# A change to a kernel

A Trainium2 kernel in raw Bass. Each change is traced through the code before it is run; then its result is given, and at the end why.

## The inputs

The reference program's inputs, by name, type and shape:

~~~text
L0_attn_x: float32 [1, 4096, 256]
L0_attn_w_in: float32 [512, 256]
L0_attn_b_in: float32 [512]
L0_attn_A: float32 [256, 64]
L0_attn_Bm: float32 [256, 64]
L0_attn_Cm: float32 [256, 64]
L0_attn_Dv: float32 [256]
L0_attn_w_out: float32 [256, 256]
L0_attn_b_out: float32 [256]
L0_attn_g_norm: float32 [256]
L0_ffn_wg: float32 [256, 8]
L0_ffn_w1: float32 [8, 256, 1024]
L0_ffn_b1: float32 [8, 1024]
L0_ffn_w2: float32 [8, 1024, 256]
L0_ffn_b2: float32 [8, 256]
L1_attn_Wq_down: float32 [256, 1024]
L1_attn_Wk_down: float32 [256, 1024]
L1_attn_Wv_down: float32 [256, 1024]
L1_attn_Wq_up_c: float32 [64, 8]
L1_attn_Wq_up_e: float32 [64, 8]
L1_attn_Wk_up_c: float32 [64, 8]
L1_attn_Wk_up_e: float32 [64, 8]
L1_attn_Wv_up: float32 [64, 16]
L1_attn_Wc: float32 [256, 256]
L1_ffn_input_ids: int32 [2, 128]
L1_ffn_gate_w: float32 [16, 256]
L1_ffn_gate_b: float32 [16]
L1_ffn_w13: float32 [16, 256, 256]
L1_ffn_w2: float32 [16, 256, 128]
L1_ffn_w13_s: float32 [256, 256]
L1_ffn_w2_s: float32 [256, 128]
~~~

## The kernel

This version passes the check below. Parts that the changes do not touch are left out, as marked.

~~~python
from contextlib import ExitStack
import concourse.bass as bass
from concourse import mybir
P = 128
ACT = mybir.ActivationFunctionType
ALU = mybir.AluOpType
AX = mybir.AxisListType
F32 = mybir.dt.float32
BF16 = mybir.dt.bfloat16
U32 = mybir.dt.uint32
F32R = mybir.dt.float32r
T = 4096
D = 256
# ... lines 14 to 17 left out
NT = T // P
NPAIR = TP // P
CH = 512
CHUNKS = 16
# ... lines 22 to 26 left out
JR, RR = 16, 8
X_RUNS = ((0, 8), (8, 16), (16, 24), (24, 32), (32, (WARM + LEN) // BX))
HELD = 32
E_MOE = 8
K_MOE = 2
HID = 1024
CAP = K_MOE * ((T + E_MOE - 1) // E_MOE)
# ... lines 34 to 41 left out
    def __init__(self, sem, base=0):
        self.sem, self.base, self.n = sem, base, 0
# ... lines 44 to 47 left out
def project_in(nc, k, a):
    with ExitStack() as ctx:
        sb, sem = k.sbuf(ctx), k.stage_sem
# ... lines 51 to 61 left out
        const_ready, squares, meansq, root, scaled = (sem(n) for n in (
# ... lines 63 to 71 left out
        ps = k.psum
# ... lines 73 to 109 left out
        def _(pool):
# ... lines 111 to 115 left out
            pool.affine_select(out=k.ident[:, :], in_=k.ident[:, :], compare_op=ALU.not_equal, fill=1.0,
                               base=0, pattern=[[-1, P]], channel_multiplier=1).then_inc(const_ready, 1)
# ... lines 118 to 204 left out
        def _(act):
            act.wait_ge(const_ready, 5)
            for c in range(NC):
# ... lines 208 to 215 left out
                act.activation(rms[:, c % 2, :], ps[:, c, :], ACT.Sqrt, bias=k.eps[:, 0:1], scale=1.0 / D).then_inc(root, 1)
# ... lines 217 to 241 left out
def load_x_rows(sp, k, a, blk):
    for j in range(JR):
        sp.dma_start(k.X[RR * j:RR * j + RR, blk % 2, :, j, :].bitcast(F32),
                     a["x_rows"][blk].rearrange("(m j) (r e) -> j r m e", j=JR, r=RR)[j]).then_inc(k.rows_in[blk % 2], 16)
def scan_chunks(nc, k, a):
# ... lines 247 to 254 left out
    with ExitStack() as ctx:
        sb, sem = k.sbuf(ctx), k.stage_sem
# ... lines 257 to 265 left out
        ps = k.psum
# ... lines 267 to 274 left out
        def _(sp):
            loaded = 0
            for blk in range(2, NBX):
# ... lines 278 to 287 left out
                if blk >= 12 and loaded < NG_LN:
# ... lines 289 to 296 left out
                    sp.dma_start(a["outbox"][loaded * 1024:(loaded + 1) * 1024, :].rearrange("(s p) c -> p s c", p=P),
                                 k.zeros[:, :].unsqueeze(1).to_broadcast([P, 8, D])).then_inc(k.outbox_zeroed, 16)
                    loaded += 1
        @block.tensor
        def _(pe):
            def products(t):
                blk, tl = t // BX, t % BX
                if tl == 0:
                    pe.wait_ge(k.rows_in[blk % 2], 16 * JR * (blk // 2 + 1))
                for g in range(G):
                    if t:
                        pe.wait_ge(h_ready, G * (t - 1) + g + 1)
                    for m in (2 * g, 2 * g + 1):
                        half = (m % 2) * JR * CHUNKS
# ... lines 311 to 332 left out
        def _(pool):
            for t in range(1, STEPS):
                for g, (d0, d1) in enumerate(pool_parts):
                    pool.wait_ge(h_ready, G * (t - 1) + g + 1)
                    pool.tensor_tensor(ha[:, d0:d1, :], state(t - 1, d0, d1),
                                       k.A2[:, d0:d1].unsqueeze(2).to_broadcast([P, d1 - d0, CHUNKS]), ALU.mult).then_inc(pool_ha, 1)
        @block.vector
        def _(dve):
            def decay(t):
                dve.wait_ge(h_ready, G * t)
                dve.tensor_tensor(ha[:, POOL_D:P, :], state(t - 1, POOL_D, P),
                                  ps[:, 0, POOL_D:P].unsqueeze(2).to_broadcast([P, P - POOL_D, CHUNKS]), ALU.mult).then_inc(dve_ha, 1)
            def add(t, g):
# ... lines 346 to 350 left out
                dve.tensor_tensor(u(g), u(g), ha[:, GD * g:GD * (g + 1), :], ALU.add).then_inc(u_ready, 1)
# ... lines 352 to 379 left out
            dve.tensor_tensor(diff.rearrange("p (d c) -> p d c", c=CHUNKS - 1), warm[:, :, 1:], state(STEPS - 1, 0, P)[:, :, 0:CHUNKS - 1],
                              ALU.not_equal).then_inc(compared, 1)
            turn_y(NBY - 1)
            dve.wait_ge(compared, 1)
            dve.tensor_reduce(count[:, :], diff, AX.X, ALU.add).then_inc(counted, 1)
# ... lines 385 to 410 left out
def scan_steps(nc, k, a):
    U = 8
    with ExitStack() as ctx:
        sb, sem = k.sbuf(ctx), k.stage_sem
# ... lines 415 to 424 left out
        def _(dve):
            dve.memset(h[:, (U - 1) % 2, :, :], 0.0).then_inc(zeroed, 1)
            dve.wait_ge(zeroed, 1)
            with dve.Fori(0, TP // U) as i:
                base = i * U
                dve.tensor_copy(xs[:, :, :], k.xpT[:, :, bass.ds(base + WARM, U)]).then_inc(x_slab, 1)
                dve.wait_ge(x_slab, i + 1)
                for t in range(U + 1):
                    if t < U:
                        if t > 0:
                            dve.wait_ge(h_ready, base + t)
                        dve.tensor_tensor(ha[:, t % 2, :, :], h[:, (t - 1) % 2, :, :], k.A[:, :, :], ALU.mult).then_inc(ha_ready, 1)
                        dve.wait_ge(ha_ready, base + t + 1)
# ... lines 438 to 441 left out
                    else:
                        dve.wait_ge(h_ready, base + U)
                    if t > 0:
                        for c in range(DH):
                            last = dve.tensor_tensor_reduce(out=junk[:, :], in0=h[:, (t - 1) % 2, c, :], in1=k.csum[:, c, :],
                                                            scale=1.0, scalar=0.0, op0=ALU.mult, op1=ALU.add,
                                                            accum_out=ys[:, c, t - 1:t])
                            last.then_inc(y_ready, 1)
                            dve.wait_ge(y_ready, (base + t - 1) * DH + c + 1)
# ... lines 451 to 467 left out
class Norm:
# ... lines 469 to 471 left out
    def stats(self, dve, g):
        k = self.k
        added, aggregated, _, _, _ = k.ln_sems
        for n in range(g * LNG, (g + 1) * LNG):
            dve.bn_stats(k.stats[:, n, :], k.stream[:, n, :]).then_inc(added, 1)
# ... lines 477 to 486 left out
    def apply(self, dve, g):
        k = self.k
        _, _, root, inv, normed = k.ln_sems
        dve.wait_ge(root, NT // LNG * self.turn + g + 1)
        dve.reciprocal(k.rstd[:, g * LNG:(g + 1) * LNG], k.rstd[:, g * LNG:(g + 1) * LNG]).then_inc(inv, 1)
        dve.wait_ge(inv, NT // LNG * self.turn + g + 1)
# ... lines 493 to 499 left out
def project_out(nc, k, a, fold):
    norm = Norm(k)
    assert CH == LNG * P
    with ExitStack() as ctx:
        sb, sem = k.sbuf(ctx), k.stage_sem
# ... lines 505 to 512 left out
        ps = k.psum
        block = ctx.enter_context(nc.Block())
        @block.sync
        def _(sp):
# ... lines 517 to 520 left out
            for g in range(NG_LN):
                rows = slice(g * LNG // 2, (g + 1) * LNG // 2)
                norm.wait(sp, g)
                sp.dma_start(a["inbox"][0:T, :].rearrange("(i p j) c -> p i (j c)", p=P, j=2)[:, rows, :],
                             k.stream[:, :, :].rearrange("p (i j) c -> p i (j c)", j=2)[:, rows, :]).then_inc(k.rows_out, 16)
        @block.gpsimd
        def _(pool):
            fold["zeros"](pool)
            pool.iota(counts[:, 0:P], pattern=[[1, P]], base=0, channel_multiplier=0).then_inc(counted, 1)
            pool.iota(counts[:, P:P + 2], pattern=[[1, 2]], base=0, channel_multiplier=2).then_inc(counted, 1)
# ... lines 531 to 534 left out
            for g in range(NG_LN):
                pool.wait_ge(k.x_in[g], 16)
                tiles = k.stream[:, g * LNG:(g + 1) * LNG, :]
                pool.tensor_tensor(tiles, tiles, bo[:, :].unsqueeze(1).to_broadcast([P, LNG, D]), ALU.add).then_inc(biased, 1)
        @block.vector
        def _(dve):
# ... lines 541 to 546 left out
            for i in range(NPAIR):
# ... lines 548 to 551 left out
                dve.tensor_tensor(pair, pair, ps[:, i % 4, 0:D].unsqueeze(1).to_broadcast([P, 2, D]), ALU.add).then_inc(added, 1)
# ... lines 553 to 619 left out
def make_indices(nc, k):
    with ExitStack() as loc:
# ... lines 622 to 625 left out
        def _(pool):
            pool.iota(iota_i[:, :], pattern=[[1, 16]], base=0, channel_multiplier=0).then_inc(made, 1)
            pool.memset(k.before[:, :], 1.0).then_inc(tri, 1)
            pool.wait_ge(tri, 1)
            pool.affine_select(out=k.before[:, :], in_=k.before[:, :], compare_op=ALU.is_ge, fill=0.0,
                               base=-1, pattern=[[1, P]], channel_multiplier=-1).then_inc(tri, 1)
# ... lines 632 to 635 left out
def route_tokens(nc, k, a, fold):
    with ExitStack() as ctx:
        sb, sem = k.sbuf(ctx), k.stage_sem
# ... lines 639 to 642 left out
        mask = sb("route_mask", [P, K_MOE, NT, E_MOE])
# ... lines 644 to 653 left out
        at = sb("route_at", [P, 2, NA], U32)
# ... lines 655 to 663 left out
        ps = k.psum
# ... lines 665 to 686 left out
        def _(act):
# ... lines 688 to 690 left out
            for i in range(4):
# ... lines 692 to 697 left out
                for j in range(2):
                    act.activation(who[:, some, 1, :].rearrange("p (i j) q -> p i j q", j=2)[:, :, j, :],
                                   in_tile[:, some, :].rearrange("p (i j) q -> p i j q", j=2)[:, :, j, :], ACT.Copy,
                                   scale=k.in_pair[:, j:j + 1]).then_inc(low_ready, 1)
            fold["scalar"](act)
        @block.vector
        def _(dve):
# ... lines 705 to 720 left out
            masked = sem("route_masked")
            last.then_inc(masked, 1)
            dve.wait_ge(masked, 1)
# ... lines 724 to 756 left out
            for i in range(4):
                some = slice(i * CHUNK, (i + 1) * CHUNK)
                dve.tensor_tensor(in_tile[:, some, :], k.lane[:, 0:NQ].unsqueeze(1).to_broadcast([P, CHUNK, NQ]),
                                  tile_of[:, some].unsqueeze(2).to_broadcast([P, CHUNK, NQ]), ALU.is_equal).then_inc(tiles_ready, 1)
            for i in range(4):
                some = slice(i * CHUNK, (i + 1) * CHUNK)
                dve.tensor_tensor(in_lane[:, some, :], k.lane[:, :].unsqueeze(1).to_broadcast([P, CHUNK, P]),
                                  lane_of[:, some].unsqueeze(2).to_broadcast([P, CHUNK, P]), ALU.is_equal).then_inc(lanes_ready, 1)
# ... lines 765 to 776 left out
def experts(nc, k, a):
    ST = CAP // P
# ... lines 779 to 783 left out
    with ExitStack() as ctx:
        sb, sem = k.sbuf(ctx), k.stage_sem
# ... lines 786 to 797 left out
        x_in = [sem(f"moe_x_in{g}") for g in range(ST // G)]
# ... lines 799 to 802 left out
        ps = k.psum
# ... lines 804 to 890 left out
        def _(dve):
# ... lines 892 to 902 left out
            def body(e, more):
# ... lines 904 to 912 left out
                for u in range(NY):
                    dve.wait_ge(summed, NY * e + u + 1)
                    dve.tensor_tensor(ye[:, 2 * u:2 * u + 2, :], ps[:, 6 + u % 2, :].rearrange("p (s d) -> p s d", s=2),
                                      b2[:, bass.ds(e, 1), :].to_broadcast([P, 2, D]), ALU.add).then_inc(saved, 1)
# ... lines 917 to 923 left out
        def _(pool):
# ... lines 925 to 938 left out
            for e in range(E_MOE):
# ... lines 940 to 944 left out
                if e >= 1:
                    pool.wait_ge(y_out, 16 * ST * e)
# ... lines 947 to 954 left out
            pool.wait_ge(y_out, 16 * ST * E_MOE)
NH = 16
HD = D // NH
HE = HD // 2
LAT = 64
NCH = T // CH
QT = CH // P
# ... lines 962 to 964 left out
MASKED = -1e30
def fold_weights(k, a, ctx):
    sb, sem = k.sbuf(ctx), k.sem
# ... lines 968 to 975 left out
    def load(sp):
# ... lines 977 to 979 left out
        for g in range(2):
            rows = slice(g * LAT, (g + 1) * LAT)
            for w, (c, e) in enumerate(((a["wq_up_c"], a["wq_up_e"]), (a["wk_up_c"], a["wk_up_e"]))):
                sp.dma_start(up[rows, w, g, 0:HE], c).then_inc(up_in, 16)
                sp.dma_start(up[rows, w, g, HE:HD], e).then_inc(up_in, 16)
# ... lines 985 to 1027 left out
def combine_and_project(nc, k, a):
# ... lines 1029 to 1034 left out
    with ExitStack() as ctx:
        sb, sem = k.sbuf(ctx), k.stage_sem
# ... lines 1037 to 1051 left out
        ps = k.psum
        def columns(part, i):
# ... lines 1054 to 1057 left out
        def bank(m, r, rot=0):
# ... lines 1059 to 1099 left out
        def _(pool):
# ... lines 1101 to 1104 left out
            pool.memset(k.v[:, :, :, HD:HD + 1], 1.0).then_inc(v_ones, 1)
# ... lines 1106 to 1111 left out
        def _(pe):
# ... lines 1113 to 1127 left out
            def plain(m):
# ... lines 1129 to 1132 left out
                project(ps[:, bank(m, PLAIN), :], k.wfold, 0, w, slice(c % XR * CH, (c % XR + 1) * CH)).then_inc(projected[PLAIN], 1)
            def rotated(m):
# ... lines 1135 to 1139 left out
                project(ps[:, bank(m, ROT, 1), :], k.wrot, 0, w, cols).then_inc(projected[ROT], 1)
# ... lines 1141 to 1162 left out
        def _(act):
# ... lines 1164 to 1176 left out
            def v_copy(m):
                act.wait_ge(v_done, m + 1)
                act.activation(k.v[:, 2 * m:2 * m + 2, :, 0:HD], ps[:, 6, :].rearrange("p (n e d) -> p n e d", n=2, d=HD), ACT.Copy).then_inc(v_copied, 1)
# ... lines 1180 to 1200 left out
        def _(dve):
            def add(n, c):
# ... lines 1203 to 1206 left out
                dve.scalar_tensor_tensor(k.stream[:, n, :], got[:, n // 2 % (R // 2), c, n % 2 * D:(n % 2 + 1) * D], k.gate[:, c, n:n + 1], k.stream[:, n, :],
                                         ALU.mult, ALU.add).then_inc(added if c else first, 1)
# ... lines 1209 to 1217 left out
            def rope(m):
# ... lines 1219 to 1224 left out
                dve.tensor_tensor(rest[:, m % 2, :], ps[:, bank(m, ROT), :], cos[:, c % 2, :], ALU.mult).then_inc(t1_ready, 1)
                dve.tensor_tensor(t2[:, m % 2, :], ps[:, bank(m, ROT, 1), :], sin[:, c % 2, :], ALU.mult).then_inc(t2_ready, 1)
                dve.wait_ge(t1_ready, m + 1)
                dve.wait_ge(t2_ready, m + 1)
                dve.tensor_tensor(rest[:, m % 2, :], rest[:, m % 2, :], t2[:, m % 2, :], ALU.add).then_inc(rotated, 1)
            def invert(g):
                _, _, root, inv, _ = k.ln_sems
                tiles = slice(g * LNG, (g + 1) * LNG)
                dve.wait_ge(root, NT // LNG * norm.turn + g + 1)
                dve.reciprocal(k.rstd[:, tiles], k.rstd[:, tiles]).then_inc(inv, 1)
                dve.wait_ge(inv, NT // LNG * norm.turn + g + 1)
# ... lines 1236 to 1253 left out
MIDDLE = ((0, 7), (1, 6), (2, 5), (3, 4))
RISING = ((0, 1), (2, 3), (4, 5), (6, 7))
NPH = NH // 2
NSEG = NPH * len(MIDDLE)
SEGMENTS = RISING + (NPH - 2) * MIDDLE + RISING[::-1]
RING_P = 6
GROUP = 1
WIDE_S = 2
RING_S = 2
S_BANKS = WIDE_S * RING_S
RING_ST = 7 - S_BANKS
SROWS = 3 * HD
MROWS = 2
HALF = CH // 2
def attention_units():
    units = [(n, qc, kt) for n in range(NSEG) for qc in SEGMENTS[n] for kt in range(QT * (qc + 1))]
    rows = [(n, x, i, m) for n in range(NSEG) for x, qc in enumerate(SEGMENTS[n])
            for i in range(QT * qc, QT * qc + QT) for m in range(qc + 1)]
    return units, rows
def heads_of_S(s):
    if WIDE_S == 2:
        return s, (0, 1)
    return s // 2, (s % 2,)
def bank_of_S(s, j):
    return 2 * (s % RING_S) + j if WIDE_S == 2 else s % RING_S
def head_of_T(t):
    return (t % 2) if WIDE_S == 2 else 1 - t % 2
# ... lines 1281 to 1287 stand in the diff
    pe, half, act, dve = 0, [0, 0], 0, 0
    st = av = s = turn = 0
    item, consumed, exped, maxed = 0, {}, {}, {}
    av_end, o_copied, folded, landed = {}, 0, {}, {}
    order_pe, order_dve, order_act = [], [], []
    to_act, to_dve = [], []
    def stream(start, j, columns, diag):
        begin = max(start, half[j])
        half[j] = begin + 30 + 0.42 * columns + (110 if diag else 0)
        return half[j] + LATENCY
    while True:
        while to_act or to_dve:
            queues = [(max(q[0][0], t), name) for q, t, name in ((to_act, act, "act"), (to_dve, dve, "dve")) if q]
            start, name = min(queues)
            if start >= pe:
                break
            ready, kind, x, cost = (to_act if name == "act" else to_dve).pop(0)
            end = start + cost
            if name == "act":
                act = end
# ... lines 1308 to 1314 stand in the diff
                else:
                    o_copied = end
            else:
                dve = end
                order_dve.append((kind, x))
                maxed[x] = end
                r, heads = heads_of_S(x)
                n = rows[r][0]
                if r == last_row[n] and heads[-1] == 1:
                    dve += CLOSE
                    order_dve.append(("MFIN", n))
                    folded[n] = dve
        can = []
        if st < n_t and GROUP * av > st // 2 - RING_P and (item < RING_ST or item - RING_ST in consumed):
            n = units[st // 2][0]
            if n in landed:
                ready = max(landed[n], consumed[item - RING_ST] + SEEN if item >= RING_ST else 0)
                can.append((max(pe, ready), act + sum(w[3] for w in to_act), "ST", st))
        last_exp = 2 * GROUP * (av + 1) - 1
        if last_exp < st and last_exp in exped:
            n, qc, kt = units[GROUP * av]
            if kt or not any(w[1] == "OCOPY" for w in to_act):
                ready = max(exped[last_exp], o_copied if kt == 0 else 0) + SEEN
                can.append((max(pe, ready, max(half)), pe + REACT - 300 * (st // 2 - GROUP * av - 2), "AV", av))
        if s < n_s and (s < RING_S or s - RING_S in maxed) and (st == n_t or rows[heads_of_S(s)[0]][0] <= units[st // 2][0] + 2):
            ready = maxed[s - RING_S] + SEEN if s >= RING_S else 0
            can.append((max(pe, ready), dve + sum(w[3] for w in to_dve), "S", s))
        if turn in folded and (item < RING_ST or (item - RING_ST) in consumed):
            ready = max(folded[turn], consumed[item - RING_ST] if item >= RING_ST else 0) + SEEN
            can.append((max(pe, ready), pe - 2000, "MTURN", turn))
        if not can:
            if not to_act and not to_dve:
                if landed and st < n_t and units[st // 2][0] not in landed:
                    raise ValueError("stuck")
                return order_pe, order_act, order_dve, max(pe, act, dve)
            pe = max(pe, min(max(q[0][0], t) for q, t in ((to_act, act), (to_dve, dve)) if q)) + 1
            continue
        soonest = min(c[0] for c in can)
        pending = [max(q[0][0], t) for q, t in ((to_act, act), (to_dve, dve)) if q]
        if pending and min(pending) < soonest:
            pe = max(pe, min(pending) + 1)
            continue
        start, _, kind, x = min((c for c in can if c[0] <= soonest + SOON), key=lambda c: c[1])
# ... lines 1358 to 1364 stand in the diff
            st += 1
        elif kind == "AV":
            pe = start + 60
            for n, qc, kt in units[GROUP * x:GROUP * (x + 1)]:
                pe += 2 * 0.91 * min(HALF, CH - max(0, kt - QT * qc) * P)
            half[:] = [pe, pe]
            av_end[x] = pe + 100
            av += 1
            if kt == QT * qc + QT - 1:
                to_act.append((pe + 300, "OCOPY", (n, SEGMENTS[n].index(qc)), 350))
        elif kind == "S":
            r, heads = heads_of_S(x)
# ... lines 1377 to 1386 stand in the diff
            half[:] = [pe, pe]
            to_act.append((pe + LATENCY, "MCOPY", (x, item), 250))
            item += 1
            turn += 1
        order_pe.append((kind, x))
def attention(nc, k, a):
    units, rows = attention_units()
    plan_pe, plan_act, plan_dve, _ = attention_plan()
    NU = len(units)
    SCALE = HD ** -0.5
    slots, item = {}, 0
    for kind, x in plan_pe:
        if kind == "ST":
            slots["ST", x] = item
            item += 1
# ... lines 1402 to 1407 stand in the diff
    last_row = {n: r for r, (n, x, i, m) in enumerate(rows)}
    s_before = {n: (last_row[n] + 1) * 2 // WIDE_S for n in range(NSEG)}
    chunk_of = {(n, x): 2 * n + x for n in range(NSEG) for x in range(2)}
    last_group = {(n, SEGMENTS[n].index(qc)): u // GROUP for u, (n, qc, kt) in enumerate(units)}
    with ExitStack() as ctx:
        sb, sem = k.sbuf(ctx), k.stage_sem
        q = sb("q_rows", [P, 2, T], F32R)
        kk = sb("k_rows", [P, 2, T], F32R)
        pt = sb("probs_T", [P, RING_P, 2, CH])
        oacc = sb("o_acc", [P, 3, HALF])
        mx = sb("row_max", [P, 4, 2, 2 * QT, NCH])
        m = sb("max_f", [P, 2, 2, 2 * QT])
        nm = sb("neg_max", [P, 2, P], F32R)
        mT = sb("neg_max_T", [32, 2, P], F32R)
# ... lines 1422 to 1430 stand in the diff
        m_out, m_in = sem("at_m_out"), sem("at_m_in")
        o_out, sums_in, inverted, inv_out, o_in, scaled = (sem("at_" + n) for n in (
            "o_out", "sums_in", "inverted", "inv_out", "o_in", "scaled"))
        qk_in = [sem(f"at_qk_in{b}") for b in range(2)]
        first_in = [sem(f"at_first_in{c}") for c in range(4)]
        ps = k.psum
        block = ctx.enter_context(nc.Block())
        def load_first(eng, dst, w, parts, c):
            cols = slice(2 * CH * c, 2 * CH * (c + 1))
            for j in range(2):
                for r, part in enumerate(parts):
                    at = 64 * j + r * HD
                    eng.dma_start(dst[at:at + HD, 0, cols].bitcast(F32),
                                  a["qk_rows"][w, part, j].rearrange("r x t -> (r x) t")[:, cols]).then_inc(first_in[c], 16)
        @block.sync
        def _(sp):
            def load(p):
                b = p % 2
                if p >= 2:
                    sp.wait_ge(st_done, slots["ST", 2 * first_unit[4 * (p - 1)] - 1] + 1)
                for j in range(2):
                    e = 2 * p + j
                    for dst, w, parts in ((q, 0, (HIGH, LOW, HIGH)), (kk, 1, (HIGH, HIGH, LOW))):
                        for r, part in enumerate(parts):
                            at = 64 * j + r * HD
                            sp.dma_start(dst[at:at + HD, b, :].bitcast(F32),
                                         a["qk_rows"][w, part, e].rearrange("r x t -> (r x) t")).then_inc(qk_in[b], 16)
            def maxima(n):
                p, (qa, qb) = n // 4, SEGMENTS[n]
                sp.wait_ge(taken, slots["MTURN", n] + 1)
                sp.dma_start(a["max_parts"][n % 4, :, :], mT[:, n % 2, :].bitcast(F32)).then_inc(m_out, 16)
                sp.wait_ge(m_out, 16 * (n + 1))
                if n:
                    sp.wait_ge(m_in, 32 * n)
                for j in range(2):
                    at = 64 * j + SROWS
                    sp.dma_start(q[at:at + MROWS, p % 2, :].bitcast(F32).rearrange("r (c t) -> r c t", t=CH)[:, qa:qb + 1:qb - qa, :],
                                 a["max_parts"][n % 4, 16 * j:16 * (j + 1), :].rearrange("(s c t) p -> s c (t p)", s=2, c=2)).then_inc(m_in, 16)
            for c in range(4):
                load_first(sp, q, 0, (HIGH, LOW, HIGH), c)
            for b in range(2):
                for j in range(2):
# ... lines 1473 to 1534 stand in the diff
                n, x, i, mm = rows[r]
                p, b = n // 4, n // 4 % 2
                if s == 0 or rows[heads_of_S(s - 1)[0]][0] != n:
                    if p == 0:
                        pe.wait_ge(first_in[n], 16 * 12)
                    elif n % 4 == 0:
                        pe.wait_ge(qk_in[b], 16 * 12 * ((p + 1) // 2))
# ... lines 1542 to 1557 stand in the diff
                n, qc, kt = units[u]
                b = n // 4 % 2
                at_item = slots["ST", t]
                if t == 0:
                    pe.wait_ge(ones_in, 64)
                if t == 2 * first_unit[n]:
                    pe.wait_ge(m_in, 32 * (n + 1))
                if at_item >= RING_ST:
# ... lines 1566 to 1584 stand in the diff
                    for j in range(2):
                        for half in range(2):
                            lo = max(0, max(0, kt - QT * qc) * P - HALF * half)
                            if lo < HALF:
                                at = 32 * (2 * j + half)
                                last = pe.matmul(ps[at:at + HD + 1, 7, lo:HALF], k.v[:, kt, 2 * (n // 4) + j, :],
                                                 pt[:, u % RING_P, j, HALF * half + lo:HALF * (half + 1)],
                                                 start=(kt == 0), stop=(kt == QT * qc + 1 + 2 * half))
                last.then_inc(av_done, 1)
            def turn(n):
                at_item = slots["MTURN", n]
                pe.wait_ge(m_ready, n + 1)
                if at_item >= RING_ST:
                    pe.wait_ge(taken, at_item + 1 - RING_ST)
                pe.transpose(ps[:, S_BANKS + at_item % RING_ST, 0:P], nm[:, n % 2, :].bitcast(F32), k.ident[:, :]).then_inc(st_done, 1)
# ... lines 1600 to 1609 left out
        def _(act):
            for c in range(4):
                load_first(act, kk, 1, (HIGH, HIGH, LOW), c)
            for kind, x in plan_act:
                if kind == "EXP":
                    t, at_item = x
                    u, j = t // 2, head_of_T(t)
                    n, qc, kt = units[u]
                    o = max(0, kt - QT * qc) * P
                    act.wait_ge(st_done, at_item + 1)
                    if u >= RING_P:
                        act.wait_ge(av_done, (u - RING_P) // GROUP + 1)
                    act.activation(pt[:, u % RING_P, j, o:CH], ps[:, S_BANKS + at_item % RING_ST, o:CH], ACT.Exp, scale=SCALE).then_inc(taken, 1)
                elif kind == "MCOPY":
                    n, at_item = x
                    act.wait_ge(st_done, at_item + 1)
                    if n >= 2:
                        act.wait_ge(m_out, 16 * (n - 1))
                    act.activation(mT[:, n % 2, :], ps[0:32, S_BANKS + at_item % RING_ST, 0:P], ACT.Copy).then_inc(taken, 1)
                else:
                    c = chunk_of[x]
                    act.wait_ge(av_done, last_group[x] + 1)
                    if c >= 3:
                        act.wait_ge(o_out, 16 * (c - 2))
                    act.activation(oacc[:, c % 3, :], ps[:, 7, 0:HALF], ACT.Copy).then_inc(o_copied, 1)
        @block.vector
        def _(dve):
# ... lines 1637 to 1642 stand in the diff
                    dve.wait_ge(inv_out, 16 * (n - 1))
                dve.reciprocal(rcp[:, n % 2, :], sums[:, n % 2, :]).then_inc(inverted, 1)
            def finish(n):
                now = m[:, n % 2, :, :]
                high, low = (nm[:, n % 2, 0:32].rearrange("p (j s x) -> p j s x", j=2, s=2)[:, :, part, :] for part in (HIGH, LOW))
                dve.wait_ge(maxed, s_before[n])
                if n >= 2:
                    dve.wait_ge(taken, slots["MTURN", n - 2] + 1)
                for x, qc in enumerate(SEGMENTS[n]):
                    here = slice(QT * x, QT * (x + 1))
                    dve.tensor_reduce(now[:, :, here], mx[:, n % 4, :, here, 0:qc + 1], AX.X, ALU.max).then_inc(m_step, 1)
                dve.wait_ge(m_step, 3 * n + 2)
# ... lines 1655 to 1660 stand in the diff
                    n, c, i, mm = rows[r]
# ... lines 1662 to 1667 stand in the diff
                    if x >= 3:
                        invert(x - 3)
            for n in range(NSEG - 3, NSEG):
                invert(n)
def project_attention(nc, k, a, xT):
    norm = Norm(k)
    PAIRS_LN = LNG // 2
    with ExitStack() as ctx:
        sb, sem = k.sbuf(ctx), k.stage_sem
# ... lines 1677 to 1679 left out
        ps = k.psum
# ... lines 1681 to 1724 left out
        def _(dve):
# ... lines 1726 to 1731 left out
            for n in range(NT):
                dve.wait_ge(projected, n + 1)
                dve.tensor_tensor(k.stream[:, n, :], k.stream[:, n, :], ps[:, 4 + n % 4, 0:D], ALU.add).then_inc(added, 1)
# ... lines 1735 to 1745 left out
NE = 16
# ... lines 1747 to 1750 left out
def weigh_experts(nc, k, a, xT):
    with ExitStack() as ctx:
        sb, sem = k.sbuf(ctx), k.stage_sem
# ... lines 1754 to 1764 left out
        mask = sb("mask_b", [P, NT, NE])
        total = sb("total_b", [P, NT])
        loaded, logits, scored, step = (sem("we_" + n) for n in ("loaded", "logits", "scored", "step"))
        ps = k.psum
# ... lines 1769 to 1774 left out
        def _(pe):
# ... lines 1776 to 1784 left out
            for n in range(NT):
                pe.wait_ge(l_copied, n // QT + 1)
# ... lines 1787 to 1824 left out
def swiglu_experts(nc, k, a, xT, out):
# ... lines 1826 to 1828 left out
    with ExitStack() as ctx:
        sb, sem = k.sbuf(ctx), k.stage_sem
# ... lines 1831 to 1839 left out
        ps = k.psum
        block = ctx.enter_context(nc.Block())
        def units(eng, first, step):
# ... lines 1843 to 1854 left out
        def _(sp):
# ... lines 1856 to 1862 left out
            for c in range(NCH):
                norm.wait(sp, c)
                tiles = slice(c * QT // 2, (c + 1) * QT // 2)
                sp.dma_start(out.rearrange("(i p j) c -> p i (j c)", p=P, j=2)[:, tiles, :],
                             k.stream[:, :, :].rearrange("p (i j) c -> p i (j c)", j=2)[:, tiles, :]).then_inc(stored, 16)
# ... lines 1868 to 1974 left out
def build_program(nc, a, out):
    with ExitStack() as ctx:
        k = Parts()
        k.passing = []
        def stage_sem(name):
            k.passing.append(nc.alloc_semaphore(name=name))
            return k.passing[-1]
        k.stage_sem = stage_sem
        k.sem = lambda name: nc.alloc_semaphore(name=name)
        k.sbuf = lambda c: (lambda name, shape, dt=F32: c.enter_context(nc.sbuf_tensor(name, shape, dt)))
        sb = k.sbuf(ctx)
        k.psum = ctx.enter_context(nc.psum_tensor("psum", [P, 8, CH], F32))
        k.stream = sb("stream", [P, NT, D])
# ... lines 1988 to 1994 left out
        k.ln_sems = [k.sem("ln_" + n) for n in ("stats", "aggregated", "root", "inv", "normed")]
# ... lines 1996 to 1999 left out
        k.before = sb("before", [P, P])
# ... lines 2001 to 2011 left out
def build_attention(nc, k, a, out):
    with ExitStack() as ctx:
        sb = k.sbuf(ctx)
        a["qk_rows"] = nc.dram_tensor("qk_rows", [2, 2, NH, 2, HE, T], F32).ap()
        a["max_parts"] = nc.dram_tensor("max_parts", [4, 32, P], F32).ap()
        a["o_raw"] = nc.dram_tensor("o_raw", [NSEG, 2, P, HALF], F32).ap()
        a["o_inv"] = nc.dram_tensor("o_inv", [NSEG, 2 * QT * HALF], F32).ap()
# ... lines 2019 to 2024 left out
        k.attnT = sb("attn_T", [P, DH, T])
# ... lines 2026 to 2032 left out
def build_scan(nc, k, a):
    with ExitStack() as scan:
# ... lines 2035 to 2040 left out
        k.rows_in = [k.stage_sem(f"x_rows_in{i}") for i in range(2)]
# ... lines 2042 to 2089 left out
def rope_tables():
    import numpy as np
    inv = (np.float32(1.0) / np.float32(10000.0) ** (np.arange(0, HE, 2, dtype=np.float32) / np.float32(HE))).astype(np.float32)
# ... lines 2093 to 2109 left out
~~~

## The check

Each version is built for the chip and then run in the instruction-level simulator with its race detector on. The run must end, and the outputs must be finite and agree with the reference within bounds. A version can fail by a data race, a semaphore race, a deadlock, NaN or inf, wrong values, a read of memory that it has not written, or a refusal by the build. The simulator fills memory that was never written with NaN and refuses most reads of bytes that still belong to an earlier tile.

## Change 1, to the kernel above

~~~diff
--- before.py
+++ after.py
@@ -1281,7 +1281,7 @@
 def attention_plan():
     units, rows = attention_units()
     SEEN, SOON = 80, 100
-    LATENCY, LANDED, CLOSE, REACT = 270, 6000, 900, 1000
+    LATENCY, LANDED, CLOSE, REACT, SELECT = 270, 6000, 900, 1000, 700
     last_row = {n: r for r, (n, x, i, m) in enumerate(rows)}
     n_s = len(rows) * 2 // WIDE_S
     n_t = len(units) * 2
@@ -1308,7 +1308,8 @@
                 order_act.append((kind, x))
                 if kind == "EXP":
                     consumed[x[1]] = end
-                    exped[x[0]] = end
+                    n, qc, kt = units[x[0] // 2]
+                    exped[x[0]] = end + (SELECT if kt >= QT * qc else 0)
                 elif kind == "MCOPY":
                     consumed[x[1]] = end
                     landed[x[0]] = end + LANDED
@@ -1358,7 +1359,7 @@
         if kind == "ST":
             n, qc, kt = units[x // 2]
             columns = CH - max(0, kt - QT * qc) * P
-            ready = stream(start, head_of_T(x), columns, kt >= QT * qc)
+            ready = stream(start, head_of_T(x), columns, False)
             pe = max(start, half[head_of_T(x)] - 240) + 60
             to_act.append((ready, "EXP", (x, item), 30 + columns / 0.954))
             item += 1
@@ -1377,10 +1378,10 @@
             n, _, i, m = rows[r]
             columns = min(CH, (i + 1) * P - m * CH)
             for j in heads:
-                ready = stream(start, j, columns, m == i // QT)
+                ready = stream(start, j, columns, False)
                 start = max(start, half[j] - 240) + 60
             pe = start
-            to_dve.append((ready, "MAX", x, (60 + len(heads) * columns) / 0.96))
+            to_dve.append((ready, "MAX", x, (60 + len(heads) * columns + (400 if m == i // QT else 0)) / 0.96))
             s += 1
         else:
             pe = max(start, max(half)) + 120
@@ -1402,6 +1403,8 @@
         elif kind == "MTURN":
             slots["MTURN", x] = item
             item += 1
+    diagonal = [u for u, (n, qc, kt) in enumerate(units) if kt >= QT * qc]
+    last_unit = {n: u for u, (n, qc, kt) in enumerate(units)}
     first_unit = {}
     for u, (n, qc, kt) in enumerate(units):
         first_unit.setdefault(n, u)
@@ -1422,9 +1425,9 @@
         sums = sb("o_sums", [P, 2, 16])
         rcp = sb("o_inverse", [P, 2, 16])
         scale = sb("o_scale", [P, 2, 2, CH])
-        iden = [sb(f"ident_half{h}", [P, P], BF16) for h in range(2)]
-        mask = [sb(f"mask_q_k{h}", [P, P], BF16) for h in range(2)]
-        maskT = [sb(f"mask_k_q{h}", [P, P], BF16) for h in range(2)]
+        mask = sb("mask_q_k", [P, P])
+        corners = sem("at_corners")
+        masked = sem("at_masked")
         consts, cleared, ones_in = (sem("at_" + n) for n in ("consts", "cleared", "ones_in"))
         s_done, maxed, m_step, m_ready = (sem("at_" + n) for n in ("s_done", "maxed", "m_step", "m_ready"))
         st_done, taken, av_done, o_copied = (sem("at_" + n) for n in ("st_done", "taken", "av_done", "o_copied"))
@@ -1473,62 +1476,69 @@
                     at = 64 * j + SROWS
                     sp.dma_start(kk[at:at + MROWS, b, :].bitcast(F32).rearrange("r (x p) -> r x p", p=P),
                                  k.ones[0:MROWS, :].unsqueeze(1).to_broadcast([MROWS, NT, P])).then_inc(ones_in, 16)
-            for n in range(NSEG):
-                maxima(n)
+            def sums_out(n):
+                for x in range(2):
+                    c = chunk_of[n, x]
+                    sp.wait_ge(o_copied, c + 1)
+                    sp.dma_start(a["o_raw"][n, x], oacc[:, c % 3, :]).then_inc(o_out, 16)
+                    sp.wait_ge(o_out, 16 * (c + 1))
+                if n >= 2:
+                    sp.wait_ge(inverted, n - 1)
+                sp.dma_start(sums[:, n % 2, :],
+                             a["o_raw"][n].rearrange("x (g r) (b c) -> x g r b c", r=32, c=16)[:, :, HD]).then_inc(sums_in, 16)
+            def rows_in(n):
+                p, (qa, qb) = n // 4, SEGMENTS[n]
+                at = 32 * (p % 4)
+                sp.wait_ge(inverted, n + 1)
+                sp.dma_start(a["o_inv"][n].rearrange("(p c) -> p c", p=P), rcp[:, n % 2, :]).then_inc(inv_out, 16)
+                sp.wait_ge(inv_out, 16 * (n + 1))
+                if n >= 2:
+                    sp.wait_ge(scaled, n - 1)
+                for j in range(2):
+                    here = slice(at + HD * j, at + HD * (j + 1))
+                    inv = a["o_inv"][n].rearrange("(x g t) -> g x t", x=2, g=2)[j]
+                    sp.dma_start(scale[here, n % 2, :, :], inv.unsqueeze(0).to_broadcast([HD, 2, CH])).then_inc(o_in, 16)
+                    for x, qc in enumerate((qa, qb)):
+                        sp.dma_start(k.attnT[here, p // 4, qc * CH:(qc + 1) * CH].rearrange("d (h c) -> d h c", h=2),
+                                     a["o_raw"][n, x].rearrange("(j h r) c -> j r h c", j=2, h=2)[j, 0:HD]).then_inc(o_in, 16)
+            for n in range(NSEG + 2):
+                if n >= 2:
+                    sums_out(n - 2)
+                if n < NSEG:
+                    maxima(n)
+                if n >= 4:
+                    rows_in(n - 4)
                 if n == 1:
                     load(1)
                 if n % 4 == 0 and 1 < n // 4 + 1 < NPH and n:
                     load(n // 4 + 1)
+            rows_in(NSEG - 2)
+            rows_in(NSEG - 1)
         @block.gpsimd
         def _(pool):
-            for h in range(2):
-                for t in (iden[h], mask[h], maskT[h]):
-                    pool.memset(t[:, :], 0.0).then_inc(consts, 1)
-            pool.wait_ge(consts, 6)
-            for h in range(2):
-                for half in range(2):
-                    rows_ = slice(64 * half, 64 * half + 64)
-                    pool.affine_select(out=iden[h][rows_, :], in_=iden[h][rows_, :], compare_op=ALU.not_equal, fill=1.0,
-                                       base=64 * h, pattern=[[-1, P]], channel_multiplier=1).then_inc(consts, 1)
-                    pool.affine_select(out=mask[h][rows_, :], in_=mask[h][rows_, :], compare_op=ALU.is_ge, fill=MASKED,
-                                       base=64 * h, pattern=[[-1, P]], channel_multiplier=1).then_inc(consts, 1)
-                    pool.affine_select(out=maskT[h][rows_, :], in_=maskT[h][rows_, :], compare_op=ALU.is_ge, fill=MASKED,
-                                       base=-64 * h, pattern=[[1, P]], channel_multiplier=-1).then_inc(consts, 1)
+            pool.memset(mask[:, :], 0.0).then_inc(consts, 1)
+            pool.wait_ge(consts, 1)
+            pool.affine_select(out=mask[:, :], in_=mask[:, :], compare_op=ALU.is_ge, fill=MASKED,
+                               base=0, pattern=[[-1, P]], channel_multiplier=1).then_inc(consts, 1)
             def normalize(n):
                 p, (qa, qb) = n // 4, SEGMENTS[n]
                 at = 32 * (p % 4)
-                pool.wait_ge(inverted, n + 1)
-                pool.dma_start(a["o_inv"][n].rearrange("(p c) -> p c", p=P), rcp[:, n % 2, :]).then_inc(inv_out, 16)
-                pool.wait_ge(inv_out, 16 * (n + 1))
-                if n >= 2:
-                    pool.wait_ge(scaled, n - 1)
-                for j in range(2):
-                    here = slice(at + HD * j, at + HD * (j + 1))
-                    inv = a["o_inv"][n].rearrange("(x g t) -> g x t", x=2, g=2)[j]
-                    pool.dma_start(scale[here, n % 2, :, :], inv.unsqueeze(0).to_broadcast([HD, 2, CH])).then_inc(o_in, 16)
-                    for x, qc in enumerate((qa, qb)):
-                        pool.dma_start(k.attnT[here, p // 4, qc * CH:(qc + 1) * CH].rearrange("d (h c) -> d h c", h=2),
-                                       a["o_raw"][n, x].rearrange("(j h r) c -> j r h c", j=2, h=2)[j, 0:HD]).then_inc(o_in, 16)
                 pool.wait_ge(o_in, 96 * (n + 1))
                 out = k.attnT[at:at + 32, p // 4, :].rearrange("d (c t) -> d c t", t=CH)[:, qa:qb + 1:qb - qa, :]
                 pool.tensor_tensor(out, out, scale[at:at + 32, n % 2, :, :], ALU.mult).then_inc(scaled, 1)
-            for n in range(NSEG):
-                for x in range(2):
-                    c = chunk_of[n, x]
-                    pool.wait_ge(o_copied, c + 1)
-                    pool.dma_start(a["o_raw"][n, x], oacc[:, c % 3, :]).then_inc(o_out, 16)
-                    pool.wait_ge(o_out, 16 * (c + 1))
-                if n >= 2:
-                    pool.wait_ge(inverted, n - 1)
-                pool.dma_start(sums[:, n % 2, :],
-                               a["o_raw"][n].rearrange("x (g r) (b c) -> x g r b c", r=32, c=16)[:, :, HD]).then_inc(sums_in, 16)
-                if n >= 2:
-                    normalize(n - 2)
-            normalize(NSEG - 2)
-            normalize(NSEG - 1)
+            for u in diagonal:
+                n, qc, kt = units[u]
+                o = (kt - QT * qc) * P
+                pool.wait_ge(taken, slots["ST", 2 * u + 1] + 1)
+                corner = pt[:, u % RING_P, :, o:o + P]
+                pool.affine_select(out=corner, in_=corner, compare_op=ALU.is_ge, fill=0.0, base=0,
+                                   pattern=[[0, 2], [1, P]], channel_multiplier=-1).then_inc(masked, 1)
+                if u == last_unit[n] and n >= 4:
+                    normalize(n - 4)
+            for n in range(NSEG - 4, NSEG):
+                normalize(n)
         @block.tensor
         def _(pe):
-            pe.wait_ge(consts, 18)
             pe.wait_ge(cleared, 2)
             def scores(s):
                 r, heads = heads_of_S(s)
@@ -1542,16 +1552,10 @@
                 if s >= RING_S:
                     pe.wait_ge(maxed, s - RING_S + 1)
                 width = min(CH, (i + 1) * P - mm * CH)
-                diag = mm == i // QT
                 for j in heads:
                     at = slice(64 * j, 64 * j + SROWS)
                     last = pe.matmul(ps[:, bank_of_S(s, j), 0:width], q[at, b, i * P:(i + 1) * P], kk[at, b, mm * CH:mm * CH + width],
-                                     start=True, stop=not diag)
-                if diag:
-                    for h in range(2):
-                        for j in heads:
-                            at = slice(64 * j, 64 * j + 64)
-                            last = pe.matmul(ps[:, bank_of_S(s, j), width - P:width], iden[h][at, :], mask[h][at, :], start=False, stop=(h == 1))
+                                     start=True, stop=True)
                 last.then_inc(s_done, 1)
             def scores_T(t):
                 u, j = t // 2, head_of_T(t)
@@ -1566,19 +1570,15 @@
                     pe.wait_ge(taken, at_item + 1 - RING_ST)
                 bank = S_BANKS + at_item % RING_ST
                 o = max(0, kt - QT * qc) * P
-                diag = kt >= QT * qc
                 at = slice(64 * j, 64 * j + SROWS + MROWS)
-                last = pe.matmul(ps[:, bank, o:CH], kk[at, b, kt * P:(kt + 1) * P],
-                                 q[at, b, qc * CH + o:(qc + 1) * CH], start=True, stop=not diag)
-                if diag:
-                    at = slice(64 * j, 64 * j + 64)
-                    for h in range(2):
-                        last = pe.matmul(ps[:, bank, o:o + P], iden[h][at, :], maskT[h][at, :], start=False, stop=(h == 1))
-                last.then_inc(st_done, 1)
+                pe.matmul(ps[:, bank, o:CH], kk[at, b, kt * P:(kt + 1) * P],
+                          q[at, b, qc * CH + o:(qc + 1) * CH], start=True, stop=True).then_inc(st_done, 1)
             def values(g):
                 pe.wait_ge(taken, slots["ST", 2 * GROUP * (g + 1) - 1] + 1)
                 for u in range(GROUP * g, GROUP * (g + 1)):
                     n, qc, kt = units[u]
+                    if kt >= QT * qc:
+                        pe.wait_ge(masked, diagonal.index(u) + 1)
                     c = chunk_of[n, SEGMENTS[n].index(qc)]
                     if kt == 0 and c:
                         pe.wait_ge(o_copied, c)
@@ -1637,6 +1637,7 @@
             dve.memset(nm[:, :, :].bitcast(F32), 0.0).then_inc(cleared, 1)
             dve.memset(ps[:, 7, :], 0.0).then_inc(cleared, 1)
             dve.wait_ge(cleared, 2)
+            dve.wait_ge(consts, 2)
             def invert(n):
                 dve.wait_ge(sums_in, 16 * (n + 1))
                 if n >= 2:
@@ -1655,6 +1656,7 @@
                 dve.tensor_scalar(high, now, -1.0, None, ALU.mult).then_inc(m_step, 1)
                 dve.wait_ge(m_step, 3 * n + 3)
                 dve.scalar_tensor_tensor(low, now, -1.0, high.bitcast(F32), ALU.mult, ALU.subtract).then_inc(m_ready, 1)
+            cut = 0
             for kind, x in plan_dve:
                 if kind == "MAX":
                     r, heads = heads_of_S(x)
@@ -1662,6 +1664,11 @@
                     width = min(CH, (i + 1) * P - mm * CH)
                     dve.wait_ge(s_done, x + 1)
                     banks = slice(bank_of_S(x, heads[0]), bank_of_S(x, heads[-1]) + 1)
+                    if mm == i // QT:
+                        corner = ps[:, banks, width - P:width]
+                        dve.tensor_tensor(corner, corner, mask[:, :].unsqueeze(1).to_broadcast([P, len(heads), P]), ALU.add).then_inc(corners, 1)
+                        cut += 1
+                        dve.wait_ge(corners, cut)
                     dve.tensor_reduce(mx[:, n % 4, heads[0]:heads[-1] + 1, QT * c + i % QT, mm], ps[:, banks, 0:width], AX.X, ALU.max).then_inc(maxed, 1)
                 else:
                     finish(x)
~~~

### Trace

1. The diff in its order.
- Planner: `SELECT`=700 delays `exped` for diagonal units; the `diag` stream cost becomes `False`; MAX costs more on diagonal rows.
- `diagonal`, `last_unit`: index tables over `units`.
- Buffers: six BF16 [P,P] tiles become one F32 `mask`; semaphores `corners`, `masked` are added.
- SP: gains `sums_out` (`o_raw`, `sums`; `o_out`, `sums_in`) and `rows_in` (`o_inv`, `scale`, `k.attnT`; `inv_out`, `o_in`), interleaved with `maxima`/`load`.
- Pool: `consts` falls from 18 to 2; corners of `pt` are cut in place, with `normalize(n-4)` in between.
- PE: mask matmuls and the `consts` wait go; `values` waits on `masked`.
- DVE: waits `consts` 2, adds `mask` to a PSUM corner, waits `corners`.

2. Planner. `n, qc, kt = units[x[0] // 2]` rebinds names that other branches set before use. A larger `exped` only moves `ready`. `to_act` and `to_dve` are still popped from the front, so ACT order remains item order and `taken >= slot+1` still means that item. The planner changes engine order, not slot legality.

3. Space. Each partition drops 6×256 = 1536 bytes and gains 512. This closes.

4. The mask constant. Pool: `memset` increments `consts` to 1, `wait_ge(consts, 1)`, then `affine_select` brings it to 2. DVE's `wait_ge(consts, 2)` precedes its first use. The condition is partition − column ≥ 0, keep 0, else −1e30; the partition of an S bank is the query and the column the key, so keys up to the query are kept. PE no longer reads any of these tiles; `turn` uses `k.ident`.

5. The DVE corner. For i=5, mm=1: width = 6·128−512 = 256, corner columns 128:256, keys 640..767 against queries 640..767. For i=3, mm=0: width 512, corner 384:512, inside the bank. `banks` spans two banks, so corner and broadcast mask are both [P,2,P]. One input is PSUM F32, the other SBUF, and the output is F32 PSUM; the Trainium skill's PSUM page allows one PSUM tensor input and 4-byte writes. The following reduce waits `corners` at `cut`, the same-engine fence the VectorE page demands. PE returns to the bank only on `maxed`, which that reduce raises.

6. The Pool corner of `pt`. Can Pool read before both heads are written? It waits `taken` at `slots["ST", 2u+1]+1`; head 2u has the earlier slot and ACT is FIFO. For o=128 the cut is columns 128:256, which EXP wrote (`o:CH`). Keep where column − partition ≥ 0, that is query ≥ key: correct for a transposed tile. The pattern [[0,2],[1,P]] matches [2,P]. `pt` is SBUF, legal for Pool. `values` waits `masked >= diagonal.index(u)+1`; units are taken in order on both engines. EXP reuses the slot after `av_done`, which follows `masked`. Future keys may give exponents above 1 before the cut, but the fill replaces them; overflow would need a scaled excess near 88, which the printed lines do not suggest.

7. Does SP's new order lock? Segment sizes: (0,1)=12 units, (2,3)=28, (4,5)=44, (6,7)=60, MIDDLE=36; NSEG=32. Iteration n does `sums_out(n-2)`, `maxima(n)`, `rows_in(n-4)`.
- ST of segment n needs `m_in` 32(n+1), hence `o_copied` for segment n−2. ST leads AV by at most `RING_P`=6 units and segment n−1 has at least 12, so PE issued the AVs of n−2 earlier.
- `sums_out(n-2)` needs `inverted >= n-3`, which is `invert(n-4)`, run after `finish(n-1)`. `maxima(n-1)`, already done, needed that finish.
- `invert(n-4)` needs `sums_in` from iteration n−2 and `inv_out` 16(n−5), that is `rows_in(n-6)`, also iteration n−2.

8. The DVE side: after `finish(x)` comes `invert(x-3)`, waiting for `sums_out(x-3)` and `rows_in(x-5)`, both in SP iteration x−1. Could PE stand at an S of segment x+1 first? The planner permits that S only once the next ST is in x−1 or later, which requires `landed[x-1]`, so MTURN x−1 and the AVs of x−3 precede it. No cycle.

9. ACT side: OCOPY chunk c waits `o_out` 16(c−2). For (n,1), c−3 = 2n−2 is segment n−1's first chunk, stored in iteration n+1. Iteration n must finish first: `rows_in(n-4)` needs `invert(n-4)`, present, and `scaled >= n-5`, from `normalize(n-6)` at the last unit of n−2, whose `o_in` came from iteration n−2. `load` at n%4==0 waits only for the last ST before segment n. Closed.

10. Pool side: `normalize(n-4)` at the last unit of n (masked first) needs `rows_in(n-4)`, iteration n, whose needs precede that unit. For the first trips, n=0..3 run no normalize. Tail: iteration 33 does `sums_out(31)` with `inverted >= 30` (`invert(29)`, DVE's last loop, needing `sums_out(29)` of iteration 31 and `inv_out` 16·28 from `rows_in(27)` of iteration 31), then `rows_in(29)` with `scaled >= 28`, from `normalize(27)` at the last unit of segment 31. `rows_in(30)` needs `normalize(28)` and `rows_in(31)` `normalize(29)`, both in Pool's final loop. The tail runs out.

11. Buffers on SP. `sums[n%2]` is refilled after `inverted >= n-1`; `rcp[n%2]` after `inv_out`; `scale[n%2]` after `scaled >= n-1`; `oacc[c%3]` after `o_out`. `o_raw` and `o_inv` are read after their own store's full count. All ordered.

12. Is `o_in` a semaphore race? Pool waits `o_in >= 96(n+1)`; each n gives 2·(1+2)·16 = 96. Formerly Pool met that wait before issuing the next set. Now `rows_in(n+1)` waits `scaled >= n`, which is `normalize(n-1)`, not `normalize(n)`. So no wait by SP or Pool directly orders set n's landing before set n+1 is issued, and `rows_in(30)`, `rows_in(31)` can be close together.

13. What lies between them: `rows_in(n+1)` first issues the `o_inv` store on SP's queue and waits for its full count. The DMA page says completion is not FIFO per issuing engine, but each semaphore increment is strongly ordered behind earlier writes of its SDMA engine. The `o_inv` store has 128 partitions, so 16 engines; the `o_in` copies have an outer dim of 16, so also 16. All 16 engines' `o_inv` increments therefore come after set n's data and increments. That closes it on the chip's terms. `sums_in` closes likewise: `sums(n)` to `sums(n+1)` has only the `o_out` store and its wait in between, and no consumer wait, on the Pool queue before and on SP's now. Whether the race detector credits this order on SP's queue is the remaining doubt; `maxima` does wait `m_in` 32n explicitly.

14. Weighing. Shapes, masks and engine legality close, and the wait cycles resolve. The riskiest new access is `scale`/`attnT` read by Pool behind the shared `o_in`, ordered by `sp.wait_ge(inv_out, 16 * (n + 1))`. The forecast is a pass, with a semaphore race on `o_in` as the one serious alternative.

Verdict before the run: it passes the check (chance of passing: 62 in 100).

### Result

The version failed with a semaphore race.

~~~text
SemaphoreRace: DVE (I-35513) waits for semaphore $159 at_sums_in >= 16, which can be met by SP (I-12483) (incremented it to 16) and also by SP (I-12496) (incremented it to 32): on hardware the wait may pass after either.
~~~

## Trying a fix

The message sets DVE's wait `at_sums_in >= 16`, which is `invert(0)`, against two SP increments: I-12483, the `sums` copy of `sums_out(0)`, to 16, and I-12496, that of `sums_out(1)`, to 32. `invert(0)` runs only after `finish(3)`. `sums_out(1)` waits for `o_copied` and `o_out`; its `inverted` wait starts at n=2 and then asks only for `invert(n-2)`. So neither that DVE wait nor the first copy's full count is awaited before the second copy. Step 13 let the `o_out` wait stand in; the run refuses that on SP, where the change moved the copy from Pool's queue. The repair must order each increment after the counted ones: SP waits `sums_in` itself, without a DVE dependency. `o_in` in `rows_in` likewise has no wait on SP for its own earlier count.

~~~diff
--- before.py
+++ after.py
@@ -1483,4 +1483,6 @@
                     sp.dma_start(a["o_raw"][n, x], oacc[:, c % 3, :]).then_inc(o_out, 16)
                     sp.wait_ge(o_out, 16 * (c + 1))
+                if n:
+                    sp.wait_ge(sums_in, 16 * n)
                 if n >= 2:
                     sp.wait_ge(inverted, n - 1)
@@ -1493,4 +1495,6 @@
                 sp.dma_start(a["o_inv"][n].rearrange("(p c) -> p c", p=P), rcp[:, n % 2, :]).then_inc(inv_out, 16)
                 sp.wait_ge(inv_out, 16 * (n + 1))
+                if n:
+                    sp.wait_ge(o_in, 96 * n)
                 if n >= 2:
                     sp.wait_ge(scaled, n - 1)
~~~

Before copy n, SP now sees 16n on `sums_in`, and 96n on `o_in` before the six copies of set n, so a later increment follows every one the consumer counts. Both counts come from DMAs SP issued earlier, so no new cycle over DVE or Pool arises. Buffers and totals stay as they were. The remaining risk is a second fault, in left-out lines or another shared access, that the first report hid; a pass is likelier. Chance of passing: 83 in 100.

The patched version failed with a data race.

~~~text
RaceCondition: Serialization hazard (Pool instruction with Q7 core 2 reading SBUF partitions 32-47 then Pool instruction with Q7 core 0 reading SBUF partitions 32-47): the earlier instruction is Pool instruction #714 and engine Pool is only synchronized with Pool instructions through #711 when the current instruction issues; two Q7 cores both reading, or both writing, the same 16 SBUF partitions at the same time can corrupt data and hang the Pool engine (seen on trn2 hardware). Make the Pool engine wait for the earlier instruction's completion before it issues the current one.
Earlier instruction:
[cut]
~~~

### A second try, on top of the first

The first fault is gone; another that it hid now shows. The message, cut after "Earlier instruction:", has Pool synchronized through #711 while #714 may still run. The corner `affine_select` starts at partition 0, so core 2 takes 32-47. `normalize` starts at `32 * (p % 4)`; at 32, first for `normalize(4)`, core 0 takes 32-47. #714 is likely the last corner before such a `normalize`, which waits only for `o_in`. The change set this off by putting `normalize` among the corners. The next corner after a `normalize` has the same hazard in reverse, for its wait on `taken` does not cover `scaled`. Both turns need Pool to wait for its own earlier completion: `masked` before `normalize`, `scaled` after it. Waiting only there leaves successive corners, all starting at partition 0, alone.

~~~diff
--- before.py
+++ after.py
@@ -1531,4 +1531,5 @@
                 out = k.attnT[at:at + 32, p // 4, :].rearrange("d (c t) -> d c t", t=CH)[:, qa:qb + 1:qb - qa, :]
                 pool.tensor_tensor(out, out, scale[at:at + 32, n % 2, :, :], ALU.mult).then_inc(scaled, 1)
+                pool.wait_ge(scaled, n + 1)
             for u in diagonal:
                 n, qc, kt = units[u]
@@ -1539,4 +1540,5 @@
                                    pattern=[[0, 2], [1, P]], channel_multiplier=-1).then_inc(masked, 1)
                 if u == last_unit[n] and n >= 4:
+                    pool.wait_ge(masked, diagonal.index(u) + 1)
                     normalize(n - 4)
             for n in range(NSEG - 4, NSEG):
~~~

The last unit of a segment is diagonal, so `diagonal.index(u) + 1` counts every corner issued before that `normalize`; `scaled` at n+1 counts every `normalize` through n. Both are raised by Pool instructions already issued, so the waits end by themselves and both core mappings are kept apart. No buffer or count changes. What stays open is a third fault behind this one, such as values or a left-out line; a pass is likelier. Chance of passing: 83 in 100.

The patched version passed the check.

The run confirms that the patched version passes the check; it was not run on a chip. The patch cures both reported faults and gives up overlap between `normalize` and the corners. The pair of Pool waits is more than needed where `at` is 0, since both core mappings then agree, and `scaled` also holds up the last loop, where no corner follows. The `o_in` wait was never tested alone. The first try says that the repair must order each increment after the counted ones; an order after DVE's wait would also have been safe.

## Why change 1 failed

Among DMAs that share one semaphore, an increment that a `>=` wait did not count must be ordered after that wait or after the increments it counted. This is a settled rule of the checker. Before the change `pool` issued these loads, also without a wait on `sums_in` between loads 0 and 1, and passed, likely because that queue's order was credited.

The chip is unclear for this first fault. The Trainium skill's DMA page has an increment land after earlier writes of its SDMA engine, so a full 16-engine `o_raw` store would order load 0 before load 1. That disagrees with the message, but the lowered patterns are not printed.

The second fault has another rule. Before the change, only further `normalize` calls followed one another in Pool's loop, on equal or disjoint blocks of 32 partitions, so no block changed its core.

The trace in hindsight. Step 13 went wrong. It says "`sums_in` closes likewise" while recording that no consumer wait stands between the two loads. It assumed that strong ordering on each SDMA engine, seen through the intervening `o_out` wait, would count as an order between two DMAs issued from SP. It left the checker's view as a doubt attached mainly to `o_in`.

It also worked out engine counts for `o_inv` and the `o_in` copies but none for the `sums` load, whose source view leads with x of size 2. By the DMA page that suggests at most two engines, if the pattern is lowered as written. Its count of what stands between the loads, "only the `o_out` store and its wait", was also wrong, since `maxima` and, in later iterations, `rows_in` run there too.

Steps 6 and 10 missed the second fault. They put the corners and `normalize` on one engine and followed the semaphores, but did not ask which Q7 core serves a partition when one operand starts at 0 and the next at `at`.

Step 8 holds a false step that did not decide either run. In the planner `st` is the next ST, not yet issued, so `units[st // 2][0]` being x−1 requires `landed` only for x−2, and neither `landed[x-1]` nor MTURN x−1 follows from it. Step 14 named a semaphore race on `o_in` as the one serious alternative; the two messages report `sums_in` and the Q7 cores.

The printed code showed the first gap: `maxima` waits `m_in` 32n and `o_out` is waited after each store, while `sums_in` has no such wait on SP.

The sibling in step 12, `o_in`, is covered in the patched version by `sp.wait_ge(o_in, 96 * n)`. Whether it would have been reported was not run.

To carry over. When DMAs share one cumulative semaphore, check that each increment which a wait does not count is ordered after that wait or after the increments it counted. An issuer's wait on the previous full count, or on a signal that the consumer raises after its wait, gives that order. Check it again when the DMAs move to another queue, as here from Pool to SP. A wait on another DMA's semaphore, here `o_out`, did not satisfy this checker for the `sums` loads on SP. When Pool instructions with different start partitions touch the same partitions, neighbours or not, check which Q7 core each partition falls to. Where it changes and both instructions read, or both write, those partitions, the earlier instruction must be known complete before the later one issues, by a wait or an explicit drain, unless an existing one already covers it.
